# Moving the per-block finishing work of both layers from the end of each four-chunk trip to its second chunk, on all engines, with a shorter output hand-off

A Trainium2 kernel in raw Bass, reviewed for correctness before it was run.

## The reference

~~~python
import numpy as np
import jax
import jax.numpy as jnp
def _softmax(x, axis=-1):
    return jax.nn.softmax(x, axis=axis)
def _gelu(x):
    return jax.nn.gelu(x, approximate=True)
def _silu(x):
    return jax.nn.silu(x)
def _sigmoid(x):
    return jax.nn.sigmoid(x)
def _layernorm(x, axis=-1, eps=1e-05):
    m = jnp.mean(x, axis=axis, keepdims=True)
    v = jnp.var(x, axis=axis, keepdims=True)
    return (x - m) / jnp.sqrt(v + eps)
def _scatter_add(tgt, idx, src, axis=0):
    return tgt.at[idx].add(src)
def _segment_sum(src, seg, n):
    return jax.ops.segment_sum(src, seg, n)
kernel_name = 'mk_gnn_preln_d2_gnn_r8_0a64fb'
def setup_inputs(seed: int=0):
    np.random.seed(seed)
    _w = jnp.asarray
    def _rec_inputs():
        import jax
        import jax.numpy as jnp
        _gk = jax.random.key(seed)
        x = -0.0005121 + 1.001 * jax.random.normal(jax.random.fold_in(_gk, 1), (12500, 32), jnp.float32)
        _s = jax.random.randint(jax.random.fold_in(_gk, 2), (100000,), 0, 12500, jnp.int32)
        _d = jax.random.randint(jax.random.fold_in(_gk, 3), (100000,), 0, 12500, jnp.int32)
        _loop = jnp.arange(12500, dtype=jnp.int32)
        src = jnp.concatenate([_s, _d, _loop])
        dst = jnp.concatenate([_d, _s, _loop])
        _o = jnp.argsort(dst, stable=True)
        src = src[_o]
        dst = dst[_o]
        edge_attr_32 = 0.000216709 + 1.00012 * jax.random.normal(jax.random.fold_in(_gk, 12), (212500, 32), jnp.float32)
        edge_attr_4 = 0.000714719 + 1.00021 * jax.random.normal(jax.random.fold_in(_gk, 13), (212500, 4), jnp.float32)
        return (x, src, dst, edge_attr_32, edge_attr_4)
    x, src, dst, edge_attr_32, edge_attr_4 = _rec_inputs()
    def _L0_gnn_setup():
        import jax, jax.numpy as jnp
        import numpy as np
        N_NODES = 12500
        key = jax.random.key(seed)
        k1, k2, k3, k4 = jax.random.split(key, 4)
        features = jax.random.normal(k1, (N_NODES, 32), dtype=jnp.float32)
        src = jax.random.randint(k2, (200000,), 0, N_NODES, dtype=jnp.int64)
        dst = jax.random.randint(k3, (200000,), 0, N_NODES, dtype=jnp.int64)
        weight = jax.random.normal(k4, (32, 32), dtype=jnp.float32) * (1.0 / np.sqrt(32.0))
        bias = jnp.zeros((32,), dtype=jnp.float32)
        return {'features': features, 'src': src, 'dst': dst, 'weight': weight, 'bias': bias}
    _L0_gnn_all = _L0_gnn_setup()
    _L0_gnn_in = {k: v for k, v in _L0_gnn_all.items() if k in ('weight', 'bias')}
    del _L0_gnn_all
    def _L1_gnn_setup():
        import jax, jax.numpy as jnp
        import numpy as np
        MUL = 8
        N_NODES = 12500
        N_EDGES = 100000
        EDGE_DIM = 32
        MLP_DIM = 64
        W_NUMEL = 4 * MUL * MUL
        ALPHA = 0.25
        C110 = 1.0 / np.sqrt(3.0)
        SI_SCALE = 1.0 / np.sqrt(MUL)
        key = jax.random.key(seed)
        ks = jax.random.split(key, 10)
        node_attr = jax.random.normal(ks[0], (N_NODES, 4 * MUL), dtype=jnp.float32)
        edge_index = jax.random.randint(ks[1], (2, N_EDGES), 0, N_NODES, dtype=jnp.int64)
        edge_sh = jax.random.normal(ks[2], (N_EDGES, 4), dtype=jnp.float32)
        edge_feat = jax.random.normal(ks[3], (N_EDGES, EDGE_DIM), dtype=jnp.float32)
        W1 = jax.random.normal(ks[4], (EDGE_DIM, MLP_DIM), dtype=jnp.float32) / np.sqrt(EDGE_DIM)
        b1 = jnp.zeros((MLP_DIM,), dtype=jnp.float32)
        W2 = jax.random.normal(ks[5], (MLP_DIM, W_NUMEL), dtype=jnp.float32) / np.sqrt(MLP_DIM)
        b2 = jnp.zeros((W_NUMEL,), dtype=jnp.float32)
        si_w0 = jax.random.normal(ks[6], (MUL, MUL), dtype=jnp.float32)
        si_w1 = jax.random.normal(ks[7], (MUL, MUL), dtype=jnp.float32)
        return {'node_attr': node_attr, 'edge_index': edge_index, 'edge_sh': edge_sh, 'edge_feat': edge_feat, 'W1': W1, 'b1': b1, 'W2': W2, 'b2': b2, 'si_w0': si_w0, 'si_w1': si_w1}
    _L1_gnn_all = _L1_gnn_setup()
    _L1_gnn_in = {k: v for k, v in _L1_gnn_all.items() if k in ('W1', 'b1', 'W2', 'b2', 'si_w0', 'si_w1')}
    del _L1_gnn_all
    return {'x': x, 'src': src, 'dst': dst, 'edge_attr_32': edge_attr_32, 'edge_attr_4': edge_attr_4, 'L0_gnn_weight': _L0_gnn_in['weight'], 'L0_gnn_bias': _L0_gnn_in['bias'], 'L1_gnn_W1': _L1_gnn_in['W1'], 'L1_gnn_b1': _L1_gnn_in['b1'], 'L1_gnn_W2': _L1_gnn_in['W2'], 'L1_gnn_b2': _L1_gnn_in['b2'], 'L1_gnn_si_w0': _L1_gnn_in['si_w0'], 'L1_gnn_si_w1': _L1_gnn_in['si_w1']}
def reference(x, src, dst, edge_attr_32, edge_attr_4, L0_gnn_weight, L0_gnn_bias, L1_gnn_W1, L1_gnn_b1, L1_gnn_W2, L1_gnn_b2, L1_gnn_si_w0, L1_gnn_si_w1):
    import jax
    import jax.numpy as jnp
    def _L0_gnn_ref(features, src, dst, weight, bias):
        import jax, jax.numpy as jnp
        import numpy as np
        N_NODES = 12500
        n = features.shape[0]
        ones = jnp.ones(src.shape[0], dtype=features.dtype)
        deg_out = jax.ops.segment_sum(ones, src, num_segments=n)
        deg_in = jax.ops.segment_sum(ones, dst, num_segments=n)
        norm_src = jax.lax.rsqrt(jnp.maximum(deg_out, 1.0))
        norm_dst = jax.lax.rsqrt(jnp.maximum(deg_in, 1.0))
        h = features * norm_src[:, None]
        msgs = h[src]
        agg = jax.ops.segment_sum(msgs, dst, num_segments=n)
        agg = agg * norm_dst[:, None]
        out = agg @ weight + bias
        return jax.nn.relu(out)
    def _L1_gnn_ref(node_attr, edge_index, edge_sh, edge_feat, W1, b1, W2, b2, si_w0, si_w1):
        import jax, jax.numpy as jnp
        import numpy as np
        MUL = 8
        N_NODES = 12500
        N_EDGES = 100000
        EDGE_DIM = 32
        MLP_DIM = 64
        W_NUMEL = 4 * MUL * MUL
        ALPHA = 0.25
        C110 = 1.0 / np.sqrt(3.0)
        SI_SCALE = 1.0 / np.sqrt(MUL)
        n = node_attr.shape[0]
        e = edge_sh.shape[0]
        h = jax.nn.relu(edge_feat @ W1 + b1)
        w = (h @ W2 + b2).reshape(e, 4, MUL, MUL)
        w_000, w_011, w_101, w_110 = (w[:, 0], w[:, 1], w[:, 2], w[:, 3])
        s = node_attr[:, :MUL]
        v = node_attr[:, MUL:].reshape(n, MUL, 3)
        src, dst = (edge_index[0], edge_index[1])
        s_e = s[src]
        v_e = v[src]
        sh0 = edge_sh[:, 0]
        sh1 = edge_sh[:, 1:4]
        m0 = ALPHA * (jnp.einsum('ei,eio->eo', s_e * sh0[:, None], w_000) + C110 * jnp.einsum('eim,em,eio->eo', v_e, sh1, w_110))
        m1 = ALPHA * (jnp.einsum('ei,em,eio->eom', s_e, sh1, w_011) + jnp.einsum('eim,eio->eom', v_e * sh0[:, None, None], w_101))
        out0 = jax.ops.segment_sum(m0, dst, num_segments=n)
        out1 = jax.ops.segment_sum(m1.reshape(e, MUL * 3), dst, num_segments=n).reshape(n, MUL, 3)
        out0 = out0 + SI_SCALE * (s @ si_w0)
        out1 = out1 + SI_SCALE * jnp.einsum('nim,io->nom', v, si_w1)
        return jnp.concatenate([out0, out1.reshape(n, MUL * 3)], axis=-1)
    edge_index = jnp.stack([src, dst])
    h = jnp.maximum(_layernorm(x, axis=-1), 0.0)
    x = x + _L0_gnn_ref(h, src, dst, L0_gnn_weight, L0_gnn_bias)
    h = jnp.maximum(_layernorm(x, axis=-1), 0.0)
    x = x + _L1_gnn_ref(h, edge_index, edge_attr_4, edge_attr_32, L1_gnn_W1, L1_gnn_b1, L1_gnn_W2, L1_gnn_b2, L1_gnn_si_w0, L1_gnn_si_w1)
    return x
_drawn_inputs = setup_inputs
def setup_inputs(seed=0):
    import zlib
    import numpy as np
    out = dict(_drawn_inputs(seed))
    spreads = {'L0_gnn_bias': (0.0, 0.1), 'L1_gnn_b1': (0.0, 0.1), 'L1_gnn_b2': (0.0, 0.1)}
    factors = {}
    for name, (base, spread) in spreads.items():
        noise = np.random.default_rng([zlib.crc32(name.encode()), seed]).standard_normal(out[name].shape)
        drawn = base * np.exp(spread * noise) if base else spread * noise
        out[name] = jnp.asarray(drawn.astype(out[name].dtype))
    for name, factor in factors.items():
        out[name] = (out[name] * factor).astype(out[name].dtype)
    return out
~~~

## The kernel before

This version passed the check below.

Parts that the change does not touch are left out, as marked.

~~~python
from contextlib import ExitStack
import numpy as np
import concourse.bass as bass
from concourse import mybir
ALU = mybir.AluOpType
ACT = mybir.ActivationFunctionType
F32 = mybir.dt.float32
BF16 = mybir.dt.bfloat16
I32 = mybir.dt.int32
AX = mybir.AxisListType.X
P = 128
N_NODES, N_EDGES = 12500, 212500
FEAT, HID, MUL = 32, 64, 8
BR = 4
BLOCK = P * BR
BLOCKS = -(-N_NODES // BLOCK)
NR = BLOCKS * BR
NODES = P * NR
BR_LOG, BLOCK_LOG = BR.bit_length() - 1, BLOCK.bit_length() - 1
TILES = 8
CHUNK = TILES * P
RING = 4
CHUNKS = -(-N_EDGES // (CHUNK * RING)) * RING
ITERS = CHUNKS // RING
WIN = 68
ACC_W = NODES + WIN
EARLY = 28
EARLY_ITERS = EARLY // RING
A_ITERS = EARLY // 2
A_UNITS = A_ITERS * (RING + 2)
REG_ITERS = ITERS - EARLY_ITERS
UNITS = ((0, 0), (0, 1), (1, 0), (0, 2), (0, 3), (1, 1))
N_PARAMS = 8 + RING
EPS = 1e-5
ALPHA, C110, SI_SCALE = 0.25, 1.0 / np.sqrt(3.0), 1.0 / np.sqrt(float(MUL))
HB = 16
HBATCH = CHUNKS * TILES // HB
MID_LINKS = 24
MW = 56
def gnn_program(nc, x_nodes, src_all, src_chunks, src_rows, dst_all, dst_chunks, edge_t, sh_chunks,
                w_l0, b_l0, w1, b1, w2, skip_w, sel_a, sel_b, ident_in, out):
    assert EARLY % RING == 0 and REG_ITERS > A_ITERS + 1
    assert CHUNKS % (2 * HB // TILES) == 0 and CHUNKS % 2 == 0
    with ExitStack() as ctx:
        def sb(name, shape, dt=F32):
            return ctx.enter_context(nc.sbuf_tensor(name, shape, dt))
        def sem(name):
            return ctx.enter_context(nc.semaphore(name))
        table1 = nc.dram_tensor("table1", [NODES, FEAT], F32).ap()
        table0 = nc.dram_tensor("table0", [NODES, FEAT], F32).ap()
        table2 = nc.dram_tensor("table2", [NODES, FEAT], F32).ap()
        bounds = nc.dram_tensor("bounds", [2, CHUNKS], F32).ap()
        ps = ctx.enter_context(nc.psum_tensor("ps", [P, 8, 512], F32))
        W_BANK, H_BANK, S_BANK = 0, 4, 6
        acc_a = sb("acc_a", [P, ACC_W])
        acc_b = sb("acc_b", [P, ACC_W])
        x = sb("x", [P, NR, FEAT])
        xc = sb("xc", [P, NR, FEAT])
        hn = sb("hn", [P, NR, FEAT])
        stat = sb("stat", [P, 4, NR])
# ... lines 61 to 90 left out
        T_ALL = CHUNKS * TILES
# ... lines 92 to 123 left out
        params_clear = sem("params_clear")
        zero_ready, acc_a_clear, weights_scaled = sem("zero_ready"), sem("acc_a_clear"), sem("weights_scaled")
        table0_ready, table0_out = sem("table0_ready"), sem("table0_out")
        kept = sem("kept")
# ... lines 128 to 135 left out
        gathered = [sem(f"gathered{j}") for j in range(RING)]
        onehot1_ready, seg1_done, added1 = sem("onehot1_ready"), sem("seg1_done"), sem("added1")
        mid_ready = sem("mid_ready")
        hidden_psum, hidden_ready = sem("hidden_psum"), sem("hidden_ready")
        weights_ready, weights_used = sem("weights_ready"), sem("weights_used")
        coefs_ready, vsh_ready, d_ready = sem("coefs_ready"), sem("vsh_ready"), sem("d_ready")
        prodb_ready, reduced, messages_ready = sem("prodb_ready"), sem("reduced"), sem("messages_ready")
        seg2_done, added2 = sem("seg2_done"), sem("added2")
        turned, turned_used = sem("turned"), sem("turned_used")
        acc_b_clear = sem("acc_b_clear")
        slots_opened = sem("slots_opened")
        root_asked, root_given = sem("root_asked"), sem("root_given")
        x_copied, x_shifted, x_onehot, x_seg, x_added = (
            sem(n) for n in ("x_copied", "x_shifted", "x_onehot", "x_seg", "x_added"))
        rows_ready = sem("rows_ready")
        mid_go, mid_chain, fin_go = sem("mid_go"), sem("mid_chain"), sem("fin_go")
        out_added, sums_there = sem("out_added"), sem("sums_there")
        fin_ready, out_ready, out_stored = sem("fin_ready"), sem("out_ready"), sem("out_stored")
        def by_block(dram):
            return dram.rearrange("(b p r) f -> p b r f", p=P, r=BR)
        def blocks_of(tile):
            return tile[:, :, :].rearrange("p (b r) f -> p b r f", r=BR)
        def wait(eng, s, value):
            if not isinstance(value, int) or value > 0:
                eng.wait_ge(s, value)
        def over_iterations(eng, body):
            body(0)
            with eng.Fori(1, ITERS - 1) as i:
                body(i)
            body(ITERS - 1)
        def final_blocks(eng, c):
            return eng.value_load(row_i[0:1, 2, bass.ds(c, 1)], min_val=0, max_val=BLOCKS - 1)
        def next_block(eng, done, final, finish):
            with eng.If(final > eng.snap(done, min_val=0, max_val=BLOCKS)):
                finish(eng.snap(done, min_val=0, max_val=BLOCKS - 1))
                eng.reg_add(done, done, 1)
        def other_blocks(eng, done, finish):
            with eng.Fori(eng.snap(done, min_val=0, max_val=BLOCKS - 1), BLOCKS) as b:
                finish(nc.s_assert_within(b, min_val=0, max_val=BLOCKS - 1))
        def counter(eng, name):
# ... lines 176 to 180 left out
        def block_rows(dram, b):
            return by_block(dram)[:, bass.ds(b, 1), :, :].rearrange("p b r f -> p (b r) f")
        def block_columns(tile, b):
            return tile[:, bass.ds(b * BR, BR), :]
        assert BLOCK <= CHUNK and 2 * BLOCK <= NR * FEAT
        staged1 = ef[0:FEAT + 1, 0:BLOCK]
        flat_hn = hn[:, :, :].rearrange("p r f -> p (r f)")
        staged2 = [flat_hn[:, 0:BLOCK], flat_hn[0:96, BLOCK:2 * BLOCK]]
        mid_ps = ps[:, W_BANK, 0:BR * (FEAT + 1)].rearrange("p (r f) -> p r f", f=FEAT + 1)
        fin_ps = ps[:, S_BANK, 256:256 + BR * FEAT].rearrange("p (r f) -> p r f", f=FEAT)
        GATH = 16 * TILES
        w_ps = [ps[:, W_BANK + 2 * b:W_BANK + 2 * b + 2, :].rearrange("p b (u w) -> p (b u) w", w=256)
# ... lines 193 to 195 left out
        def _(sp):
# ... lines 197 to 217 left out
            def load_from(dram, c):
                return dram[c] if isinstance(c, int) else dram[bass.ds(c, 1)].rearrange("a p k -> (a p) k")
            with sp.Fori(0, EARLY_ITERS - 1) as i:
                load1(i)
            sp.dma_start(early_src, src_rows[0:1, :].to_broadcast([P, CHUNK])).then_inc(early_src_in, 16)
# ... lines 223 to 226 left out
            for k in range(2):
                sp.dma_start(bound[:, k, :], bounds[k:k + 1, :].to_broadcast([P, CHUNKS])).then_inc(bounds_in, 16)
            with sp.Fori(EARLY_ITERS - 1, ITERS - 1) as i:
                load1(i)
            for j in range(RING):
                sp.wait_ge(gathered[j], GATH * ITERS)
                sp.dma_start(idx[:, j, :], src_chunks[j]).then_inc(idx_in[j], 16)
                sp.dma_start(sh[:, j, :, :], sh_chunks[j].rearrange("p (t d) -> p t d", d=4)).then_inc(sh_in[j], 16)
            sp.wait_ge(mid_ready, BLOCKS)
            for j in range(RING):
                sp.dma_start(ef[32 * j:32 * j + 32, :], edge_t[j]).then_inc(ef_in[j], 16)
            sp.wait_ge(rows_ready, 1)
            blocks2 = counter(sp, "sp_blocks2")
            def store(b):
                sp.wait_ge(out_ready, b + 1)
                sp.dma_start(block_rows(out, b), block_columns(xc, b)).then_inc(out_stored, 16)
            with sp.Fori(0, ITERS - 1) as i:
                final = final_blocks(sp, RING * i + (RING - 2))
                for j in range(RING):
                    c = RING * i + j
                    sp.wait_ge(hidden_psum, 2 * c + 2)
                    sp.dma_start(ef[32 * j:32 * j + 32, :], load_from(edge_t, c + RING)).then_inc(ef_in[j], 16)
                    sp.wait_ge(gathered[j], GATH * (i + ITERS + 1))
                    sp.dma_start(idx[:, j, :], load_from(src_chunks, c + RING)).then_inc(idx_in[j], 16)
                    sp.wait_ge(messages_ready, c + 1)
                    sp.dma_start(sh[:, j, :, :].rearrange("p t d -> p (t d)"),
                                 load_from(sh_chunks, c + RING)).then_inc(sh_in[j], 16)
                next_block(sp, blocks2, final, store)
            other_blocks(sp, blocks2, store)
            sp.wait_ge(out_stored, 16 * BLOCKS)
        @block.gpsimd
        def _(pool):
            pool.iota(iota_p, [[1, P], [0, HB]], base=0, channel_multiplier=0,
                      allow_small_or_imprecise_dtypes=True).then_inc(iota_done, 1)
            pool.iota(iota_r, [[1, NR], [0, HB]], base=0, channel_multiplier=0,
                      allow_small_or_imprecise_dtypes=True).then_inc(iota_done, 1)
            pool.iota(iota_all[:, :], [[1, NR]], base=0, channel_multiplier=0,
                      allow_small_or_imprecise_dtypes=True).then_inc(iota_done, 1)
            pool.iota(part[:, :], [[1, 1]], base=0, channel_multiplier=1,
                      allow_small_or_imprecise_dtypes=True).then_inc(iota_done, 1)
            def gather(i, table, iteration, free):
                for j in range(RING):
                    pool.wait_ge(idx_in[j], 16 * (iteration + 1))
                    free(RING * i + j, j)
                    pool.sem_inc(slots_opened, 1)
                    for t in range(TILES):
                        pool.indirect_dma_start(
# ... lines 274 to 278 left out
            def used_in(first_unit, per_iteration, position):
                def free(i):
                    return lambda c, j: pool.wait_ge(
                        onehot1_ready, first_unit + per_iteration * i + position[j] + 3)
                return free
            pool.wait_ge(table0_out, 16)
            gather(0, table0, 0, kept_four_before)
            with pool.Fori(1, EARLY_ITERS) as i:
                gather(i, table0, i, kept_four_before)
            pool.wait_ge(table1_out, 16)
            gather(EARLY_ITERS, table1, EARLY_ITERS, kept_four_before)
            beside = used_in(0, len(UNITS), [UNITS.index((0, j)) for j in range(RING)])
            alone = used_in(A_UNITS, RING, range(RING))
            with pool.Fori(0, A_ITERS) as i:
                gather(i, table1, i + (EARLY_ITERS + 1), beside(i))
            with pool.Fori(0, REG_ITERS - A_ITERS - 1) as i:
                gather(i, table1, i + (EARLY_ITERS + 1 + A_ITERS), alone(i))
            pool.wait_ge(added1, A_UNITS)
            pool.memset(acc_b[:, :], 0.0).then_inc(acc_b_clear, 1)
            pool.wait_ge(acc_b_clear, 1)
# ... lines 299 to 301 left out
            pool.wait_ge(table2_out, 16 * BLOCKS)
            over_iterations(pool, lambda i: gather(
                i, table2, i + ITERS, lambda c, j: wait(pool, d_ready, c - RING + 1)))
        @block.scalar
        def _(act):
# ... lines 307 to 317 left out
            act.dma_start(by_block(table0), blocks_of(hn)).then_inc(table0_out, 16)
            with act.Fori(0, EARLY_ITERS - 1) as i:
                keep(i)
            square_root(2)
            act.wait_ge(table1_ready, 1)
            act.dma_start(by_block(table1), blocks_of(xc)).then_inc(table1_out, 16)
            keep(EARLY_ITERS - 1)
            def next_sources(e):
                act.wait_ge(early_digits, e + 1)
                row = src_rows[e + 1:e + 2, :] if isinstance(e, int) else src_rows[bass.ds(e + 1, 1), :]
                act.dma_start(early_src, row.to_broadcast([P, CHUNK])).then_inc(early_src_in, 16)
            with act.Fori(0, EARLY - 1) as e:
                next_sources(e)
            def mid_block(b):
                for k in range(2):
                    act.wait_ge(root_asked, 2 * b + (3 + k))
                    act.activation(root[:, 0:BR], stat[:, 1, 0:BR], ACT.Sqrt).then_inc(root_given, 1)
                act.wait_ge(table2_ready, b + 1)
                act.dma_start(block_rows(table2, b), block_columns(hn, b)).then_inc(table2_out, 16)
            act.wait_ge(rows_ready, 1)
            blocks1 = counter(act, "act_blocks1")
            with act.Fori(A_ITERS, REG_ITERS - 1) as i:
                next_block(act, blocks1, final_blocks(act, RING * i + (EARLY + RING - 1)), mid_block)
            other_blocks(act, blocks1, mid_block)
            act.wait_ge(acc_b_clear, 1)
            for n in range(-(-NR // 4)):
                k = min(4, NR - 4 * n)
                act.wait_ge(turned, n + 1)
                dest = acc_b[64:96, bass.ds(4 * n // BR * BLOCK, BLOCK)].rearrange(
                    "f (p r) -> f r p", r=BR)[:, 4 * n % BR:4 * n % BR + k, :]
                act.activation(dest, ps[0:32, S_BANK + n % 2, 0:128 * k].rearrange("f (r p) -> f r p", p=P),
                               ACT.Copy).then_inc(turned_used, 1)
            def relu(i, j, h):
                if isinstance(i, int) and i >= ITERS:
                    return
                act.wait_ge(hidden_psum, 2 * (RING * i + j) + h + 1)
                act.activation(hid[0:HID, h, :], ps[0:HID, H_BANK + h, :], ACT.Relu,
                               bias=b1_s[:, 0:1]).then_inc(hidden_ready, 1)
            def coefs(i, j):
                if isinstance(i, int) and i >= ITERS:
                    return
                c = RING * i + j
                act.wait_ge(gathered[j], GATH * (i + ITERS + 1))
                act.wait_ge(sh_in[j], 16 * (i + 1))
                wait(act, weights_used, 2 * c - 2)
# ... lines 363 to 379 left out
        def _(pe):
# ... lines 381 to 405 left out
            def more_windows(c, lhs, j, b, layer):
                span = pe.value_load(row_i[0:1, 1, bass.ds(c, 1)], min_val=0, max_val=NODES)
                with pe.If(span > WIN - 1):
                    with pe.Fori(WIN, span + 1, WIN):
                        pe.reg_add(extra, extra, 1)
                        pe.wait_ge(x_onehot, pe.snap(extra))
                        segment_sums(lambda t: onehot_x[:, t, :], lhs, j, b, x_seg, layer)
            def take(n, c, j, b, rows):
                lhs = [rows]
                pe.wait_ge(onehot1_ready, n + 1)
                wait(pe, added1, n - 1)
                segment_sums(lambda t: onehot[:, b, t, :], lhs, j, b, seg1_done, 0)
                more_windows(c, lhs, j, b, 0)
            def early_norms(e):
# ... lines 420 to 423 left out
                mm.then_inc(early_norm_psum, 1)
            def beside_early(i):
                for pos, (is_early, k) in enumerate(UNITS):
                    n = len(UNITS) * i + pos
                    if is_early:
                        pe.wait_ge(early_g_ready, 2 * i + k + 1)
                        take(n, 2 * i + k, 0, pos % 2, lambda t: early_g[:, t, :])
                    else:
                        if UNITS[(pos + 1) % len(UNITS)][0]:
                            early_norms(2 * i + UNITS[pos + 1][1])
                        pe.wait_ge(gathered[k], GATH * (i + (EARLY_ITERS + 1)))
                        take(n, RING * i + (EARLY + k), k, pos % 2, lambda t: g[:, k, t, :])
            def alone(i):
                for j in range(RING):
                    pe.wait_ge(gathered[j], GATH * (i + (EARLY_ITERS + 1)))
                    take(RING * i + (A_UNITS - RING * A_ITERS + j), RING * i + (EARLY + j), j, j % 2,
                         lambda t: g[:, j, t, :])
            pe.wait_ge(acc_a_clear, 1)
            beside_early(0)
            with pe.Fori(1, A_ITERS) as i:
                beside_early(i)
            blocks1 = counter(pe, "pe_blocks1")
            def mid_block(b):
                pe.wait_ge(mid_go, b + 1)
                for r in range(BR):
                    mm = pe.matmul(mid_ps[:, r, :], by_column(staged1)[:, r, :],
                                   w_l0_s[:, :], start=True, stop=True)
                mm.then_inc(mid_ready, 1)
            pe.wait_ge(par_loaded, 16 * N_PARAMS)
            with pe.Fori(A_ITERS, REG_ITERS - 1) as i:
                alone(i)
                next_block(pe, blocks1, final_blocks(pe, RING * i + (EARLY + RING - 1)), mid_block)
            alone(REG_ITERS - 1)
            other_blocks(pe, blocks1, mid_block)
            pe.wait_ge(table2_ready, BLOCKS)
            for n in range(-(-NR // 4)):
                wait(pe, turned_used, n - 1)
                for r in range(4 * n, min(NR, 4 * n + 4)):
                    k = (r - 4 * n) * P
                    mm = pe.transpose(ps[0:32, S_BANK + n % 2, k:k + P], hn[:, r, :], ident[:, :])
                mm.then_inc(turned, 1)
            def half(i, j, ahead):
                j, h = j + ahead // 2, ahead % 2
                return i + j // RING, j % RING, h
            def beyond(i, j, h):
                return isinstance(i, int) and i >= ITERS
            def hidden(i, j, h):
                if beyond(i, j, h):
# ... lines 472 to 488 left out
            def messages_of(b):
                return [lambda t: prod_a[:, b, t, :], lambda t: msg_b[:, b, t, :]]
            def layer2(i):
                for j in range(RING):
                    c = RING * i + j
                    b = j % 2
                    hidden(*half(i, j, 3))
                    weights(*half(i, j, 2))
                    hidden(*half(i, j, 4))
                    weights(*half(i, j, 3))
                    if not (isinstance(c, int) and c == 0):
                        more_windows(c - 1, messages_of(1 - b), j, 1 - b, 1)
                    pe.wait_ge(messages_ready, c + 1)
                    wait(pe, added2, c - 1)
                    segment_sums(lambda t: onehot[:, b, t, :], messages_of(b), j, b, seg2_done, 1)
            hidden(0, 0, 0)
            hidden(0, 0, 1)
            pe.wait_ge(weights_scaled, 1)
            weights(0, 0, 0)
            hidden(0, 1, 0)
            weights(0, 0, 1)
            pe.wait_ge(turned_used, -(-NR // 4))
            blocks2 = counter(pe, "pe_blocks2")
            def out_block(b):
                pe.wait_ge(fin_go, b + 1)
                for r in range(BR):
                    pe.matmul(fin_ps[:, r, :], by_column(staged2[0])[:, r, :], sel_a_s[:, :],
                              start=True, stop=False)
                    mm = pe.matmul(fin_ps[:, r, :], by_column(staged2[1])[:, r, :], sel_b_s[:, :],
                                   start=False, stop=True)
                mm.then_inc(fin_ready, 1)
            def layer2_and_block(i):
                layer2(i)
                next_block(pe, blocks2, final_blocks(pe, RING * i + (RING - 2)), out_block)
            layer2_and_block(0)
            with pe.Fori(1, ITERS - 1) as i:
                layer2_and_block(i)
            layer2(ITERS - 1)
            more_windows(CHUNKS - 1, messages_of((CHUNKS - 1) % 2), 0, (CHUNKS - 1) % 2, 1)
            other_blocks(pe, blocks2, out_block)
        @block.vector
        def _(dve):
            extra = dve.alloc_register("dve_extra")
            copied = dve.alloc_register("dve_copied")
            dve.reg_mov(extra, 0)
            dve.reg_mov(copied, 0)
            chain = [0]
            def link(ins):
                chain[0] += 1
                ins.then_inc(dve_chain, 1)
# ... lines 539 to 542 left out
            def rsqrt(v, y, link=link, number=None):
                if number is None:
                    roots[0] += 1
                    number = roots[0]
                n = v.shape[1]
                dve.sem_inc(root_asked, 1)
                dve.wait_ge(root_given, number)
                t = stat[:, 0, 0:n]
                link(dve.reciprocal(y, root[:, 0:n]))
                link(dve.tensor_tensor(t, y, y, ALU.mult))
                link(dve.tensor_tensor(t, t, v, ALU.mult))
                link(dve.tensor_scalar(t, t, -0.5, 1.5, ALU.mult, ALU.add))
                link(dve.tensor_tensor(y, y, t, ALU.mult))
            def centre(x, xc, hn, link=link, number=None):
                n = x.shape[1]
                total, v = stat[:, 0, 0:n], stat[:, 1, 0:n]
                link(dve.tensor_reduce(total, x, AX, ALU.add))
                link(dve.tensor_scalar(v, total, -1.0 / FEAT, None, ALU.mult))
                link(dve.tensor_tensor(xc, x, v[:, :, None].to_broadcast([P, n, FEAT]), ALU.add))
                link(dve.tensor_tensor(hn, xc, xc, ALU.mult))
                link(dve.tensor_reduce(total, hn, AX, ALU.add))
                link(dve.tensor_scalar(v, total, 1.0 / FEAT, EPS, ALU.mult, ALU.add))
                rsqrt(v, stat[:, 2, 0:n], link, number)
# ... lines 566 to 596 left out
            dve.wait_ge(table0_ready, 1)
            dve.tensor_tensor(xc[:, :, :], hn[:, :, :], rows(norm_src[:, :], FEAT), ALU.mult).then_inc(table1_ready, 1)
            dve.wait_ge(dstc_loaded, 16)
            dve.tensor_reduce(mm_c[:, 0, :], dst_c, AX, ALU.min).then_inc(bounds_done, 1)
            dve.tensor_reduce(mm_c[:, 1, :], dst_c, AX, ALU.max).then_inc(bounds_done, 1)
            dve.wait_ge(dst_loaded, 16)
            link(dve.tensor_copy(dst_rel[:, :], dst_i))
            dve.memset(acc_a[:, :], 0.0).then_inc(acc_a_clear, 1)
            link(dve.memset(early_g[:, :, FEAT:FEAT + 1], 1.0))
            dve.wait_ge(bounds_in, 32)
# ... lines 607 to 620 left out
            dve.sem_inc(rows_ready, 1)
            def make_onehot(c, b, done):
                dve.tensor_tensor(onehot[:, b, :, :], iota_all[:, None, 0:WIN].to_broadcast([P, TILES, WIN]),
                                  dst_rel[:, bass.ds(c * TILES, TILES)][:, :, None].to_broadcast([P, TILES, WIN]),
# ... lines 625 to 637 left out
            def more_windows(c, b, base, span, layer):
                with dve.If(span > WIN - 1):
                    dve.reg_add(copied, copied, 1)
                    dve.tensor_copy(dst_x[:, :], dst_rel[:, bass.ds(c * TILES, TILES)]).then_inc(x_copied, 1)
                    with dve.Fori(WIN, span + 1, WIN) as off:
                        dve.wait_ge(x_copied, dve.snap(copied))
                        dve.reg_add(extra, extra, 1)
                        n = dve.snap(extra)
                        dve.tensor_scalar(dst_x[:, :], dst_x[:, :], -float(WIN), None, ALU.add).then_inc(x_shifted, 1)
                        dve.wait_ge(x_shifted, n)
                        dve.tensor_tensor(onehot_x[:, :, :], iota_all[:, None, 0:WIN].to_broadcast([P, TILES, WIN]),
# ... lines 649 to 664 left out
            def early_rows(e):
# ... lines 666 to 672 left out
                dve.wait_ge(early_chain, 2 * e + 1)
                dve.tensor_reduce(early_norm, early_sel, AX, ALU.add).then_inc(early_chain, 1)
                dve.wait_ge(early_chain, 2 * e + 2)
                dve.wait_ge(kept, EARLY)
                dve.tensor_tensor(early_g[:, :, 0:FEAT],
                                  early[:, bass.ds(e * (TILES * FEAT), TILES * FEAT)].rearrange("p (t f) -> p t f", f=FEAT),
                                  early_norm[:, :, None].to_broadcast([P, TILES, FEAT]),
                                  ALU.mult).then_inc(early_g_ready, 1)
            def take(n, c, b):
                base, span = bounds_of(c)
                dve.wait_ge(seg1_done, n + 1)
                wait(dve, added1, n)
                add_sums(base, b, 0, added1)
                more_windows(c, b, base, span, 0)
            def beside_early(i):
                for pos, (is_early, k) in enumerate(UNITS):
                    nxt_i, nxt_pos = (i, pos + 1) if pos + 1 < len(UNITS) else (i + 1, 0)
                    nxt_early, nxt_k = UNITS[nxt_pos]
                    if nxt_early:
                        early_onehots(2 * i + nxt_k)
                    make_onehot(2 * i + nxt_k if nxt_early else RING * nxt_i + (EARLY + nxt_k),
                                1 - pos % 2, onehot1_ready)
                    if is_early:
                        early_rows(2 * i + k)
                    take(len(UNITS) * i + pos, 2 * i + k if is_early else RING * i + (EARLY + k), pos % 2)
            def alone(i):
                for j in range(RING):
                    if not (isinstance(i, int) and j == RING - 1):
                        make_onehot(RING * i + (EARLY + j + 1), 1 - j % 2, onehot1_ready)
                    take(RING * i + (A_UNITS - RING * A_ITERS + j), RING * i + (EARLY + j), j % 2)
            early_r_ready, early_chain = sem("early_r_ready"), sem("early_chain")
            make_onehot(EARLY, 0, onehot1_ready)
            beside_early(0)
            with dve.Fori(1, A_ITERS) as i:
                beside_early(i)
            blocks1 = counter(dve, "dve_blocks1")
            def mid_block(b):
                step = [0]
                def link(ins):
                    step[0] += 1
                    ins.then_inc(mid_chain, 1)
                    dve.wait_ge(mid_chain, b * MID_LINKS + step[0])
                dve.tensor_copy(staged1, acc_a[0:FEAT + 1, bass.ds(b * BLOCK, BLOCK)]).then_inc(mid_go, 1)
                x_b, hn_b = block_columns(x, b), block_columns(hn, b)
                xc_b, new_x, squares = (xc[:, k * BR:(k + 1) * BR, :] for k in range(3))
                v, y = stat[:, 1, 0:BR], stat[:, 3, 0:BR]
                dve.wait_ge(mid_ready, b + 1)
                link(dve.tensor_scalar(v, mid_ps[:, :, FEAT], 1.0, None, ALU.max))
                rsqrt(v, y, link, 2 * b + 3)
                link(dve.tensor_tensor(xc_b, mid_ps[:, :, 0:FEAT], y[:, :, None].to_broadcast([P, BR, FEAT]), ALU.mult))
                link(dve.tensor_tensor(xc_b, xc_b, b_l0_s[:, None, :].to_broadcast([P, BR, FEAT]), ALU.add))
                dve.scalar_tensor_tensor(out=new_x, in0=xc_b, scalar=0.0, in1=x_b, op0=ALU.max, op1=ALU.add)
                link(dve.scalar_tensor_tensor(out=x_b, in0=xc_b, scalar=0.0, in1=x_b, op0=ALU.max, op1=ALU.add))
                centre(new_x, xc_b, squares, link, 2 * b + 4)
                y = stat[:, 2, 0:BR, None].to_broadcast([P, BR, MUL])
                link(dve.scalar_tensor_tensor(out=hn_b[:, :, 0:MUL], in0=xc_b[:, :, 0:MUL], scalar=0.0, in1=y,
                                              op0=ALU.max, op1=ALU.mult))
                for m in range(3):
                    link(dve.scalar_tensor_tensor(
                        out=hn_b[:, :, MUL + MUL * m:MUL + MUL * m + MUL], in0=xc_b[:, :, MUL + m:FEAT:3],
                        scalar=0.0, in1=y, op0=ALU.max, op1=ALU.mult))
                dve.sem_inc(table2_ready, 1)
                assert step[0] == MID_LINKS, step[0]
            dve.wait_ge(par_loaded, 16 * N_PARAMS)
            dve.wait_ge(table0_out, 16)
            dve.wait_ge(table1_out, 16)
            with dve.Fori(A_ITERS, REG_ITERS - 1) as i:
                final = final_blocks(dve, RING * i + (EARLY + RING - 1))
                alone(i)
                def block_of_sums(b):
                    dve.wait_ge(added1, RING * i + (A_UNITS - RING * A_ITERS + RING))
                    dve.sem_inc(sums_there, 1)
                    mid_block(b)
                next_block(dve, blocks1, final, block_of_sums)
            alone(REG_ITERS - 1)
            dve.wait_ge(added1, CHUNKS)
            other_blocks(dve, blocks1, mid_block)
            link(dve.memset(acc_a[:, :], 0.0))
            link(dve.tensor_scalar(w2_s[:, 0:64], w2_s[:, 0:64], float(ALPHA * C110), None, ALU.mult))
            link(dve.tensor_scalar(w2_s[:, 64:256], w2_s[:, 64:256], float(ALPHA), None, ALU.mult))
            dve.tensor_scalar(sel_b_s[64:96, :], sel_b_s[64:96, :], float(SI_SCALE), None,
                              ALU.mult).then_inc(weights_scaled, 1)
            def d_coefs(i, j):
                c = RING * i + j
                b = j % 2
                make_onehot(c, b, x_dummy)
                dve.wait_ge(coefs_ready, c + 1)
                dve.tensor_tensor(vsh[:, :, :, :], g[:, j, :, MUL:FEAT].rearrange("p t (m i) -> p t i m", m=3),
                                  sh[:, j, :, None, 1:4].to_broadcast([P, TILES, MUL, 3]),
                                  ALU.mult).then_inc(vsh_ready, 1)
                dve.wait_ge(vsh_ready, c + 1)
                dve.tensor_reduce(q[:, b, :, 0:MUL], vsh[:, :, :, :], AX, ALU.add).then_inc(d_ready, 1)
            x_dummy = sem("onehot2_ready")
            def products(c, j, h):
# ... lines 767 to 787 left out
                dve.tensor_reduce(
                    msg_b[:, b, 4 * h:4 * h + 4, 0:32].rearrange("p t (g o) -> p t g o", o=MUL),
                    prod_b[:, h, :, :, :].rearrange("p t g (i o) -> p t g o i", o=MUL),
                    AX, ALU.add).then_inc(reduced, 1)
            def finish_messages(c, j):
                b = j % 2
                dve.wait_ge(reduced, 2 * c + 2)
                dve.tensor_tensor(
                    msg_b[:, b, :, 32:56].rearrange("p t (m o) -> p t m o", m=3),
                    msg_b[:, b, :, None, 24:32].to_broadcast([P, TILES, 3, MUL]),
                    sh[:, j, :, 1:4, None].to_broadcast([P, TILES, 3, MUL]), ALU.mult).then_inc(messages_ready, 1)
            def join_sums(c, b, base, span):
                dve.wait_ge(seg2_done, c + 1)
                wait(dve, added2, c)
                add_sums(base, b, 1, added2)
                more_windows(c, b, base, span, 1)
            def layer2(i):
                last = isinstance(i, int) and i == ITERS - 1
                final = None if last else final_blocks(dve, RING * i + (RING - 2))
                for j in range(RING):
                    c = RING * i + j
                    b = j % 2
                    first = isinstance(c, int) and c == 0
                    if not first:
                        limits = bounds_of(c - 1)
                    products(c, j, 1)
                    if not first:
                        join_sums(c - 1, 1 - b, *limits)
                    finish_messages(c, j)
                    if j == RING - 1 and final is not None:
                        with dve.If(final > dve.snap(blocks2, min_val=0, max_val=BLOCKS)):
                            dve.wait_ge(added2, c)
                            dve.sem_inc(sums_there, 1)
                            stage(dve.snap(blocks2, min_val=0, max_val=BLOCKS - 1))
                    if not (isinstance(c, int) and c == CHUNKS - 1):
                        nxt = (i, j + 1) if j + 1 < RING else (i + 1, 0)
                        d_coefs(*nxt)
                        products(c + 1, nxt[1], 0)
                if not last:
                    next_block(dve, blocks2, final, out_block)
            blocks2 = counter(dve, "dve_blocks2")
            def stage(b):
                dve.tensor_copy(staged2[0], acc_a[:, bass.ds(b * BLOCK, BLOCK)])
                dve.tensor_copy(staged2[1], acc_b[0:96, bass.ds(b * BLOCK, BLOCK)]).then_inc(fin_go, 1)
            def out_block(b):
                dve.wait_ge(fin_ready, b + 1)
                dve.tensor_tensor(block_columns(xc, b), block_columns(x, b), fin_ps, ALU.add).then_inc(out_added, 1)
                dve.wait_ge(out_added, b + 1)
                dve.sem_inc(out_ready, 1)
            d_coefs(0, 0)
            products(0, 0, 0)
            dve.wait_ge(turned_used, -(-NR // 4))
            over_iterations(dve, layer2)
            join_sums(CHUNKS - 1, (CHUNKS - 1) % 2, *bounds_of(CHUNKS - 1))
            dve.wait_ge(added2, CHUNKS)
            def last_blocks(b):
                stage(b)
                out_block(b)
            other_blocks(dve, blocks2, last_blocks)
def selections():
    a = np.zeros((P, FEAT), np.float32)
# ... lines 849 to 855 left out
def kernel(x, src, dst, edge_attr_32, edge_attr_4, L0_gnn_weight, L0_gnn_bias, L1_gnn_W1, L1_gnn_b1,
           L1_gnn_W2, L1_gnn_b2, L1_gnn_si_w0, L1_gnn_si_w1):
    import concourse.bacc as bacc
    from concourse.bass_utils import run_bass_kernel_spmd
    edges = CHUNKS * CHUNK
# ... lines 861 to 899 left out
    aps = {k: nc.dram_tensor(k, v.shape, mybir.dt.from_np(v.dtype), kind="ExternalInput").ap()
           for k, v in arrays.items()}
    out = nc.dram_tensor("out", (NODES, FEAT), F32, kind="ExternalOutput").ap()
# ... lines 903 to 906 left out
~~~

## The change

Each layer finishes node blocks while later chunks are still being summed. The change introduces `LOOK = 1` and does the block hand-off after the second chunk of a trip, so that in layer 2 the staging, the two output matmuls and the final add are spread over the trip: stage at `j == LOOK`, add at `j == LOOK + 2`. The last trip of each layer now also finishes a block, so fewer are left for the tail. The output add signals `out_ready` directly, and the `out_added` semaphore goes away.

~~~diff
--- before.py
+++ after.py
@@ -29,8 +29,9 @@
 A_ITERS = EARLY // 2
 A_UNITS = A_ITERS * (RING + 2)
 REG_ITERS = ITERS - EARLY_ITERS
 UNITS = ((0, 0), (0, 1), (1, 0), (0, 2), (0, 3), (1, 1))
+LOOK = 1
 N_PARAMS = 8 + RING
 EPS = 1e-5
 ALPHA, C110, SI_SCALE = 0.25, 1.0 / np.sqrt(3.0), 1.0 / np.sqrt(float(MUL))
 HB = 16
@@ -148,9 +149,9 @@
         x_copied, x_shifted, x_onehot, x_seg, x_added = (
             sem(n) for n in ("x_copied", "x_shifted", "x_onehot", "x_seg", "x_added"))
         rows_ready = sem("rows_ready")
         mid_go, mid_chain, fin_go = sem("mid_go"), sem("mid_chain"), sem("fin_go")
-        out_added, sums_there = sem("out_added"), sem("sums_there")
+        sums_there = sem("sums_there")
         fin_ready, out_ready, out_stored = sem("fin_ready"), sem("out_ready"), sem("out_stored")
         def by_block(dram):
             return dram.rearrange("(b p r) f -> p b r f", p=P, r=BR)
         def blocks_of(tile):
@@ -240,9 +241,9 @@
             def store(b):
                 sp.wait_ge(out_ready, b + 1)
                 sp.dma_start(block_rows(out, b), block_columns(xc, b)).then_inc(out_stored, 16)
             with sp.Fori(0, ITERS - 1) as i:
-                final = final_blocks(sp, RING * i + (RING - 2))
+                final = final_blocks(sp, RING * i + (LOOK - 1))
                 for j in range(RING):
                     c = RING * i + j
                     sp.wait_ge(hidden_psum, 2 * c + 2)
                     sp.dma_start(ef[32 * j:32 * j + 32, :], load_from(edge_t, c + RING)).then_inc(ef_in[j], 16)
@@ -251,8 +252,9 @@
                     sp.wait_ge(messages_ready, c + 1)
                     sp.dma_start(sh[:, j, :, :].rearrange("p t d -> p (t d)"),
                                  load_from(sh_chunks, c + RING)).then_inc(sh_in[j], 16)
                 next_block(sp, blocks2, final, store)
+            next_block(sp, blocks2, final_blocks(sp, RING * (ITERS - 1) + (LOOK - 1)), store)
             other_blocks(sp, blocks2, store)
             sp.wait_ge(out_stored, 16 * BLOCKS)
         @block.gpsimd
         def _(pool):
@@ -335,10 +337,10 @@
                 act.wait_ge(table2_ready, b + 1)
                 act.dma_start(block_rows(table2, b), block_columns(hn, b)).then_inc(table2_out, 16)
             act.wait_ge(rows_ready, 1)
             blocks1 = counter(act, "act_blocks1")
-            with act.Fori(A_ITERS, REG_ITERS - 1) as i:
-                next_block(act, blocks1, final_blocks(act, RING * i + (EARLY + RING - 1)), mid_block)
+            with act.Fori(A_ITERS, REG_ITERS) as i:
+                next_block(act, blocks1, final_blocks(act, RING * i + (EARLY + LOOK)), mid_block)
             other_blocks(act, blocks1, mid_block)
             act.wait_ge(acc_b_clear, 1)
             for n in range(-(-NR // 4)):
                 k = min(4, NR - 4 * n)
@@ -437,24 +439,24 @@
                 for j in range(RING):
                     pe.wait_ge(gathered[j], GATH * (i + (EARLY_ITERS + 1)))
                     take(RING * i + (A_UNITS - RING * A_ITERS + j), RING * i + (EARLY + j), j, j % 2,
                          lambda t: g[:, j, t, :])
-            pe.wait_ge(acc_a_clear, 1)
-            beside_early(0)
-            with pe.Fori(1, A_ITERS) as i:
-                beside_early(i)
+                    if j == LOOK:
+                        next_block(pe, blocks1, final_blocks(pe, RING * i + (EARLY + LOOK)), mid_block)
             blocks1 = counter(pe, "pe_blocks1")
             def mid_block(b):
                 pe.wait_ge(mid_go, b + 1)
                 for r in range(BR):
                     mm = pe.matmul(mid_ps[:, r, :], by_column(staged1)[:, r, :],
                                    w_l0_s[:, :], start=True, stop=True)
                 mm.then_inc(mid_ready, 1)
+            pe.wait_ge(acc_a_clear, 1)
+            beside_early(0)
+            with pe.Fori(1, A_ITERS) as i:
+                beside_early(i)
             pe.wait_ge(par_loaded, 16 * N_PARAMS)
-            with pe.Fori(A_ITERS, REG_ITERS - 1) as i:
+            with pe.Fori(A_ITERS, REG_ITERS) as i:
                 alone(i)
-                next_block(pe, blocks1, final_blocks(pe, RING * i + (EARLY + RING - 1)), mid_block)
-            alone(REG_ITERS - 1)
             other_blocks(pe, blocks1, mid_block)
             pe.wait_ge(table2_ready, BLOCKS)
             for n in range(-(-NR // 4)):
                 wait(pe, turned_used, n - 1)
@@ -500,8 +502,10 @@
                         more_windows(c - 1, messages_of(1 - b), j, 1 - b, 1)
                     pe.wait_ge(messages_ready, c + 1)
                     wait(pe, added2, c - 1)
                     segment_sums(lambda t: onehot[:, b, t, :], messages_of(b), j, b, seg2_done, 1)
+                    if j == LOOK:
+                        next_block(pe, blocks2, final_blocks(pe, RING * i + (LOOK - 1)), out_block)
             hidden(0, 0, 0)
             hidden(0, 0, 1)
             pe.wait_ge(weights_scaled, 1)
             weights(0, 0, 0)
@@ -516,15 +520,9 @@
                               start=True, stop=False)
                     mm = pe.matmul(fin_ps[:, r, :], by_column(staged2[1])[:, r, :], sel_b_s[:, :],
                                    start=False, stop=True)
                 mm.then_inc(fin_ready, 1)
-            def layer2_and_block(i):
-                layer2(i)
-                next_block(pe, blocks2, final_blocks(pe, RING * i + (RING - 2)), out_block)
-            layer2_and_block(0)
-            with pe.Fori(1, ITERS - 1) as i:
-                layer2_and_block(i)
-            layer2(ITERS - 1)
+            over_iterations(pe, layer2)
             more_windows(CHUNKS - 1, messages_of((CHUNKS - 1) % 2), 0, (CHUNKS - 1) % 2, 1)
             other_blocks(pe, blocks2, out_block)
         @block.vector
         def _(dve):
@@ -698,14 +696,19 @@
             def alone(i):
                 for j in range(RING):
                     if not (isinstance(i, int) and j == RING - 1):
                         make_onehot(RING * i + (EARLY + j + 1), 1 - j % 2, onehot1_ready)
-                    take(RING * i + (A_UNITS - RING * A_ITERS + j), RING * i + (EARLY + j), j % 2)
+                    if j == LOOK:
+                        final = final_blocks(dve, RING * i + (EARLY + LOOK))
+                    n = RING * i + (A_UNITS - RING * A_ITERS + j)
+                    take(n, RING * i + (EARLY + j), j % 2)
+                    if j == LOOK:
+                        def block_of_sums(b):
+                            dve.wait_ge(added1, n + 1)
+                            dve.sem_inc(sums_there, 1)
+                            mid_block(b)
+                        next_block(dve, blocks1, final, block_of_sums)
             early_r_ready, early_chain = sem("early_r_ready"), sem("early_chain")
-            make_onehot(EARLY, 0, onehot1_ready)
-            beside_early(0)
-            with dve.Fori(1, A_ITERS) as i:
-                beside_early(i)
             blocks1 = counter(dve, "dve_blocks1")
             def mid_block(b):
                 step = [0]
                 def link(ins):
@@ -732,19 +735,17 @@
                         out=hn_b[:, :, MUL + MUL * m:MUL + MUL * m + MUL], in0=xc_b[:, :, MUL + m:FEAT:3],
                         scalar=0.0, in1=y, op0=ALU.max, op1=ALU.mult))
                 dve.sem_inc(table2_ready, 1)
                 assert step[0] == MID_LINKS, step[0]
+            make_onehot(EARLY, 0, onehot1_ready)
+            beside_early(0)
+            with dve.Fori(1, A_ITERS) as i:
+                beside_early(i)
             dve.wait_ge(par_loaded, 16 * N_PARAMS)
             dve.wait_ge(table0_out, 16)
             dve.wait_ge(table1_out, 16)
             with dve.Fori(A_ITERS, REG_ITERS - 1) as i:
-                final = final_blocks(dve, RING * i + (EARLY + RING - 1))
                 alone(i)
-                def block_of_sums(b):
-                    dve.wait_ge(added1, RING * i + (A_UNITS - RING * A_ITERS + RING))
-                    dve.sem_inc(sums_there, 1)
-                    mid_block(b)
-                next_block(dve, blocks1, final, block_of_sums)
             alone(REG_ITERS - 1)
             dve.wait_ge(added1, CHUNKS)
             other_blocks(dve, blocks1, mid_block)
             link(dve.memset(acc_a[:, :], 0.0))
@@ -801,40 +802,38 @@
                 wait(dve, added2, c)
                 add_sums(base, b, 1, added2)
                 more_windows(c, b, base, span, 1)
             def layer2(i):
-                last = isinstance(i, int) and i == ITERS - 1
-                final = None if last else final_blocks(dve, RING * i + (RING - 2))
                 for j in range(RING):
                     c = RING * i + j
                     b = j % 2
                     first = isinstance(c, int) and c == 0
                     if not first:
                         limits = bounds_of(c - 1)
                     products(c, j, 1)
+                    if j == LOOK:
+                        final = final_blocks(dve, c - 1)
                     if not first:
                         join_sums(c - 1, 1 - b, *limits)
                     finish_messages(c, j)
-                    if j == RING - 1 and final is not None:
+                    if j == LOOK + 2:
+                        next_block(dve, blocks2, final, out_block)
+                    if j == LOOK:
                         with dve.If(final > dve.snap(blocks2, min_val=0, max_val=BLOCKS)):
                             dve.wait_ge(added2, c)
                             dve.sem_inc(sums_there, 1)
                             stage(dve.snap(blocks2, min_val=0, max_val=BLOCKS - 1))
                     if not (isinstance(c, int) and c == CHUNKS - 1):
                         nxt = (i, j + 1) if j + 1 < RING else (i + 1, 0)
                         d_coefs(*nxt)
                         products(c + 1, nxt[1], 0)
-                if not last:
-                    next_block(dve, blocks2, final, out_block)
             blocks2 = counter(dve, "dve_blocks2")
             def stage(b):
                 dve.tensor_copy(staged2[0], acc_a[:, bass.ds(b * BLOCK, BLOCK)])
                 dve.tensor_copy(staged2[1], acc_b[0:96, bass.ds(b * BLOCK, BLOCK)]).then_inc(fin_go, 1)
             def out_block(b):
                 dve.wait_ge(fin_ready, b + 1)
-                dve.tensor_tensor(block_columns(xc, b), block_columns(x, b), fin_ps, ALU.add).then_inc(out_added, 1)
-                dve.wait_ge(out_added, b + 1)
-                dve.sem_inc(out_ready, 1)
+                dve.tensor_tensor(block_columns(xc, b), block_columns(x, b), fin_ps, ALU.add).then_inc(out_ready, 1)
             d_coefs(0, 0)
             products(0, 0, 0)
             dve.wait_ge(turned_used, -(-NR // 4))
             over_iterations(dve, layer2)
~~~

## The check

The check is the build for the chip, then a run in the instruction-level simulator with its race detector on. The run must end, and the outputs must be finite and agree with the reference within bounds. The ways it can end:

A. it passes
B. a data race: two accesses to the same memory (SBUF, PSUM or DRAM) that nothing orders, a PSUM bank conflict among them
C. a semaphore race: a wait that different increments can meet, or an increment or clear that is not ordered with a wait and can change what the wait sees
D. deadlock or hang: instructions wait on each other for ever, whether the build finds the cycle, the simulator stops, or the run times out
E. NaN or inf turns up in an output or on the way
F. wrong values: finite, but they differ from the reference by more than the check allows
G. a read of memory that was never written or still holds another tile's data, or an access out of bounds
H. the build refuses the kernel: no space, an operand or instruction that the hardware rules do not allow, or a check of the builder such as low-precision accumulation
I. the chip stops the program with an error

## The review, before the run

Constants: CHUNKS 208, ITERS 52, BLOCKS 25, A_ITERS 14, A_UNITS 84, REG_ITERS 45. The hidden lines (`segment_sums`, `add_sums`, the computation of `row_i`) are unchanged.

**The output PSUM region, the riskiest place.** `fin_ps` is bank 6, columns 256 to 383. Layer 2 sums use bank 6 for even chunks and bank 7 for odd ones.
- The output matmuls now follow the sums of chunk 4i+1 (bank 7). They wait on `fin_go`, which `stage` raises after `dve.wait_ge(added2, c)` with c = 4i+1. Vector has therefore finished reading chunk 4i's sums from bank 6.
- The sums of chunk 4i+2 then go into bank 6 while `fin_ps` is still unread. The start flag clears written-bits over the bank, not data, as the Trainium skill's PSUM page states. The `r` loop in `out_block` already depends on this: the start for r = 1 clears the bits of r = 0 before Vector reads them.
- The columns must be disjoint. Layer 2 needs two groups of WIN = 68 columns. `add_sums(base, b, layer, sem)` has no `j`, so the position does not move with `j`. The exact columns are hidden; an offset of 256 fits sums kept below it.
- Vector reads `fin_ps` at j = 3, after `join_sums` of chunk 4i+2 waited for `seg2_done` at 4i+3. Extra windows of that chunk are also exchanged inside that `join_sums`.
- The next write to bank 6 is the sums of chunk 4i+4. It waits for `messages_ready` at 4i+5, which a later Vector instruction raises.

**Removal of `out_added`.** The add now carries `.then_inc(out_ready, 1)`, and the store waits for `out_ready` at b+1, so the DMA sees the finished write. Reuse of `fin_ps` rests on Vector completing in order. `stage` already relies on that: its first copy has no increment and only the second raises `fin_go`. In `last_blocks`, `stage(b+1)` comes after the add of b, so the same argument holds.

**Staging buffers.** `staged2` is rewritten at j = 1 of a later trip, after `out_block` at j = 3 waited for `fin_ready`. `staged1` is protected by `mid_ready` as before.

**Counters agree.**
- Layer 1 on ScalarE, TensorE and Vector: i = 14 to 44, 31 evaluations, all at `RING * i + (EARLY + LOOK)`. The highest index is 205.
- Layer 2 on sync, TensorE and Vector: 52 evaluations at 4i. Vector's `c - 1` with c = 4i+1 is 4i, and sync adds the last one after its loop. The highest index is 204.
- Vector's staging `If` at j = 1 and its `next_block` at j = 3 use the same `final` and an unchanged `blocks2`.
- With 12500 nodes the largest block index is 24, which fits `max_val=BLOCKS - 1`.

**Finality.** In layer 1, `added1 >= n + 1` at j = 1 covers chunk EARLY+4i+1, the index read. All early chunks ended before i = 14. In layer 2, `added2 >= 4i+1` covers chunk 4i. Both keep the old pairing of index and wait.

**Hangs.**
- TensorE at j = 1 does its extra windows and sums before waiting on `fin_go` or `mid_go`. Vector reaches the staging needing only those.
- `products(c + 1, …, 0)` needs weights issued before the sums at j = 1.
- Sync's store waits for j = 3 of its own trip; everything Vector needs to get there was loaded earlier, or earlier in that trip.
- The mid-block `root_asked`/`root_given` numbering depends only on b, and the 24 links are unchanged.
- Onehot buffers and gather frees keep their order, because `make_onehot` for the next chunk still precedes each `take`.

**Python scope.** `blocks1`, `mid_block`, `blocks2`, `stage` and `out_block` are all bound before the functions that use them are called. `block_of_sums` is called at once, so its `n` is right. `LOOK + 2` is 3, so the add is reached in every trip.

**Numerics.** The arithmetic of each block is unchanged, and the remaining blocks still go through `other_blocks`.

Least trust: `fin_ps` living through the bank 6 sums of chunk 4i+2, since the sum columns are not shown.

Chances: A 82%, B 6%, C 1%, D 4%, E 1%, F 4%, G 1%, H 1%, I 0%.

Forecast: A

## The result

The version passed the check.

## Which parts matter

Each of these was run through the same check:

- the change without its part at lines 441 to 504 (from `pe.wait_ge(acc_a_clear, 1)`) of the kernel before: deadlocked ("DeadlockException: Deadlock detected! / simulate(): machine quiescent with 7 timeline(s) still parked — deadlock: /   core 0 I-1482: parked on SemWait { wait: SyncWait { sync_type: semaphore, id: 165, ant_name: Some("root_asked"), wait_mode: sem_ge_reg, wait_value: None, wait_reg: Some("Activation_tmp_1479") }, receive_overhead_ns: 8 }")

## Why

The full change passed, and one run shows a part that it cannot do without.

**TensorE's place in layer 1, shown by a run.** Without the part at lines 441 to 504, TensorE kept the old layer 1 position, while Vector and ScalarE used the new one. That build deadlocked, with ScalarE parked on `root_asked`. Seven timelines were parked and one is printed, so the cycle below is read from the code.
- In Vector's order at `j == LOOK`, `mid_block` raises `mid_go` and then stops at `dve.wait_ge(mid_ready, b + 1)`. The one-hot for the trip's fourth chunk is made later, in the next `j`.
- In the reduced build's TensorE order, the trip's third and fourth `take` come first, and `next_block` comes after `alone(i)`. TensorE stops at the fourth `take`'s `pe.wait_ge(onehot1_ready, n + 1)` at the latest.
- So Vector waits for a `mid_ready` behind TensorE's fourth `take`, and that `take` waits for a one-hot behind Vector's wait. ScalarE stops in its `mid_block`, because `dve.sem_inc(root_asked, 1)` in `rsqrt` comes after the `mid_ready` wait. The printed wait takes its value from a register, as `2 * b + (3 + k)` would.

In the full change TensorE calls `next_block` at `j == LOOK`, right after that chunk's `take`. What it needs from Vector there, `mid_go` included, is issued before Vector's wait on `mid_ready`.

**The same counts on every engine.** Each engine compares its own counter with a value from `row_i`, so the counters agree when all read the same entries the same number of times. In layer 1 the three engines read `RING * i + (EARLY + LOOK)` for i from 14 to 44, 31 times; Vector's last is the separate `alone(REG_ITERS - 1)`. In layer 2 TensorE and sync read `RING * i + (LOOK - 1)`, which is 4i, and Vector's `c - 1` with c = 4i + 1 is the same. TensorE and Vector run 52 trips; sync runs 51 and one call after its loop. Leaving out that call would only move a store to `other_blocks(sp, ...)`, but a missed block on TensorE could leave Vector waiting (not run).

**Complete sums before a block is copied.** In layer 1 Vector waits for `added1` at n + 1, which covers the chunk whose index was read. In layer 2 it waits for `added2` at c = 4i + 1, which covers chunk 4i. Reading 4i + 1 there without raising the wait could finish a block one chunk early (not run).

**`fin_ps` across half a trip.** The output matmuls wait for `fin_go`, so Vector has already taken chunk 4i's sums out of the sum bank. Vector reads `fin_ps` at `j == LOOK + 2`. In between, TensorE sums chunk 4i + 2 with the same `b`. The Trainium skill's PSUM page says a first matmul clears written-bits over a bank but not the data, so finished results survive if the columns are disjoint. The exact sum columns are not printed; the pass fits disjoint ones. The sums of chunk 4i + 4 wait for `messages_ready` at 4i + 5, a later Vector instruction than the read.

**Output hand-off.** The add itself raises `out_ready`, and sync's `sp.wait_ge(out_ready, b + 1)` precedes the store. Dropping `out_added` loses only Vector's wait on itself.

**Not settled.** No run left out the layer 2 edits alone. The reduced build also lacked TensorE's layer 2 call, but the `root_asked` message fits a stop already in layer 1. Speed is not shown.

## On a chip

The simulator pass leaves open whether Vector's read of `fin_ps` and the first, unsignalled copy in `stage` are really finished when a later Vector instruction raises the semaphore that TensorE waits on; the Trainium skill's PSUM page says Vector's queue is strict FIFO and that colliding accesses to one bank and quadrant raise an error. That rests on the code and on that page; no chip run is shown.

## The review in hindsight

The forecast was right. The deciding steps were "Counters agree", which counted trips and indices on each engine, and the hang item "TensorE at j = 1 does its extra windows and sums before waiting on `fin_go` or `mid_go`." The reduced build deadlocked when TensorE's position no longer matched Vector's.

That hang item gives one direction only: what TensorE finishes before Vector stages. It does not spell out the other, that Vector stops at `mid_ready` before making the one-hot for the trip's fourth chunk, so TensorE must do the block before it needs that one-hot. The lines for this are `dve.wait_ge(mid_ready, b + 1)` and `pe.wait_ge(onehot1_ready, n + 1)`. The conclusion stands all the same.

Naming `fin_ps` as the place of least trust was fair, since the sum columns are not printed and the pass is the main evidence for them.

## What to carry to other kernels

When a hand-off between engines moves to another place in a loop, review its place on every engine that takes part, and check for each wait that the partner reaches its answer before needing anything the waiter issues afterwards. Here, keeping TensorE at the old place deadlocked. Where engines decide separately whether to do a block, compare the index they read and the number of trips, the last one included. When a PSUM result must outlive later matmuls in its bank, check that its accumulation is finished, that their columns are disjoint, and that no matmul writes the bank while another engine reads it: a first matmul clears the bank's written-bits, not its data.
